# A change to a kernel

A Trainium2 kernel in raw Bass. Each change is traced through the code before it is run; then its result is given, and at the end why.

## The inputs

From the reference program:

~~~python
kernel_name = 'mk_gnn_resnorm_d1_gnn_r8_62e729'
~~~

The reference program's inputs, by name, type and shape:

~~~text
x: float32 [6250, 256]
src: int32 [200000]
dst: int32 [200000]
edge_attr_5: float32 [200000, 5]
node_type_19: int32 [6250]
L0_gnn_Wk: float32 [19, 256, 192]
L0_gnn_bk: float32 [19, 192]
L0_gnn_Wq: float32 [19, 256, 192]
L0_gnn_bq: float32 [19, 192]
L0_gnn_Wv: float32 [19, 256, 192]
L0_gnn_bv: float32 [19, 192]
L0_gnn_Wa: float32 [19, 512, 256]
L0_gnn_ba: float32 [19, 256]
L0_gnn_gamma: float32 [19, 256]
L0_gnn_beta: float32 [19, 256]
L0_gnn_w_time: float32 [32]
L0_gnn_b_time: float32 [32]
~~~

## The kernel

This version passes the check below. Parts that the changes do not touch are left out, as marked.

~~~python
import math
from contextlib import ExitStack
import numpy as np
import concourse.bass as bass
from concourse import mybir
F32 = mybir.dt.float32
BF16 = mybir.dt.bfloat16
F16 = mybir.dt.float16
I32 = mybir.dt.int32
ALU = mybir.AluOpType
ACT = mybir.ActivationFunctionType
AX = mybir.AxisListType.X
P = 128
# ... lines 14 to 17 left out
class Sizes:
    def __init__(self, x, dst, Wk, Wa, w_time):
        self.N, self.IN = x.shape
        self.E = dst.shape[0]
        self.T, _, self.PROJ = Wk.shape
        self.TD = w_time.shape[0]
        self.OUT = Wa.shape[1] // 2
        self.H = 4
# ... lines 26 to 29 left out
        self.NO = -(-self.N // P)
# ... lines 31 to 35 left out
        self.CE = self.E // P
        self.REST = self.E - self.CE * P
        self.SG = 16
        self.LN = self.SG // 2
        self.CT = -(-(self.CE + (self.REST > 0)) // (2 * self.SG)) * 2 * self.SG
        used = (self.E + self.NO * (2 * P - 1)) // (2 * P) * 2
        self.G = 8
        self.NT = -(-used // (2 * self.G)) * 2 * self.G
        self.TP = -(-used // P)
        self.SP = -(-used // self.TP)
# ... lines 46 to 53 stand in the diff
        self.ONE, self.OWN, self.LO, self.SRC, self.SLOT = 3, 4, 5, 6, 7
        self.SC = self.VW
        self.SLOTC = self.SC + self.H + 1
        self.RCW = self.SLOTC + 1
# ... lines 58 to 64 stand in the diff
    n = [0]
    def link(ins):
        n[0] += 1
        ins.then_inc(sem, 1)
        eng.wait_ge(sem, base + n[0])
    return link, n
def bc(ap, axis, count):
    shape = list(ap.shape)
    shape.insert(axis, count)
    return ap.unsqueeze(axis).broadcast_to(shape)
class Scope:
# ... lines 76 to 78 left out
    def sb(self, name, shape, dt=F32):
        return self.ctx.enter_context(self.nc.sbuf_tensor(f"{self.tag}_{name}", shape, dt))
    def pb(self, name, shape=(P, 512), dt=F32):
        return self.ctx.enter_context(self.nc.psum_tensor(f"{self.tag}_{name}", list(shape), dt))
    def sem(self, name):
        self.held.append(self.nc.alloc_semaphore(f"{self.tag}_{name}"))
        return self.held[-1]
# ... lines 86 to 90 left out
def constants(nc, k, S):
    with ExitStack() as ctx:
# ... lines 93 to 96 left out
        block = ctx.enter_context(nc.Block())
        @block.gpsimd
        def _(pool):
            link, _ = chain(pool, s_pool)
            link(nc.gpsimd.memset(k.ident[:], 0.0))
            link(nc.gpsimd.affine_select(out=k.ident[:], in_=k.ident[:], compare_op=ALU.not_equal, fill=1.0,
                                         base=0, pattern=[[-1, P]], channel_multiplier=1))
            link(nc.gpsimd.iota(ramp_i[:], pattern=[[1, P]], base=0, channel_multiplier=0))
            link(nc.gpsimd.memset(k.ones[:], 1.0))
            link(nc.gpsimd.affine_select(out=k.below[:], in_=k.ones[:], compare_op=ALU.is_gt, fill=0.0,
                                         base=0, pattern=[[1, P]], channel_multiplier=-1))
        @block.vector
        def _(dve):
            link, _ = chain(dve, s_dve)
            dve.wait_ge(s_pool, 3)
            link(nc.vector.tensor_copy(k.ident_b[:], k.ident[:]))
            link(nc.vector.tensor_copy(k.ramp[:], ramp_i[:]))
            link(nc.vector.tensor_copy(k.ramp16[:], bc(k.ramp[:], 2, 16)))
# ... lines 115 to 124 left out
def group_nodes(nc, k, S, ntype, slots, w, *params):
    T, NO, CN, NTT, N = S.T, S.NO, S.CN, S.NTT, S.N
    RN = N - CN * P
    per = 512 // NO
    parts = [(t, min(t + per, T)) for t in range(0, T, per)]
    with ExitStack() as ctx:
# ... lines 131 to 133 left out
        none = s.sb("none", [P, NTT], I32)
# ... lines 135 to 137 left out
        zero = s.sb("zero", [P, T * NO])
        st = s.sb("st", [P, 6, T])
# ... lines 140 to 143 left out
        inval = s.sb("inval", [P, NO])
# ... lines 145 to 148 left out
        s_ids, s_ty, s_none, s_in, s_n, s_dve, s_one, s_sum, s_addr, s_scat, s_out = [
            s.sem(n) for n in ("ids", "ty", "none", "in", "n", "dve", "one", "sum", "addr", "scat", "out")]
        block = ctx.enter_context(nc.Block())
        NIN = 16 * ((CN > 0) + (RN > 0))
        @block.sync
        def _(sp):
            sp.wait_ge(s_ty, 1)
            if CN:
                sp.dma_start(ty[:, 0:CN], ntype[0:CN * P].rearrange("(p c) -> p c", p=P)).then_inc(s_in, 16)
            if RN:
                sp.dma_start(ty[0:RN, CN:CN + 1], ntype[CN * P:N].unsqueeze(1)).then_inc(s_in, 16)
            sp.wait_ge(s_none, 1)
            sp.dma_start(slots.rearrange("(p c) o -> p (c o)", p=P), none[:]).then_inc(s_n, 16)
            sp.wait_ge(s_scat, 16 * NO)
            sp.dma_start(k.nodes[:], slots.rearrange("(p c) o -> p (c o)", p=P)).then_inc(s_out, 16)
            sp.wait_ge(s_out, 16)
        @block.scalar
        def _(act):
            projection_weights(nc, k, S, w, *params)
        @block.gpsimd
        def _(pool):
            last_slot = nc.gpsimd.to_reg(P * NTT - 1)
# ... lines 171 to 177 left out
            for c in range(NO):
                nc.gpsimd.indirect_dma_start(slots, bass.IndirectOffsetOnAxis(addr[:, c:c + 1], 0), ids[:, c:c + 1], None,
                                             bounds_check=last_slot, oob_is_err=False).then_inc(s_scat, 16)
            pool.wait_ge(s_scat, 16 * NO)
        @block.tensor
        def _(pe):
            pe.wait_ge(s_one, 1)
            for n, (a, b) in enumerate(parts):
                w = (b - a) * NO
                x = one[:, a:b, :].rearrange("p t c -> p (t c)")
                nc.tensor.matmul(pB[n][:, 0:w], k.below[:], x, start=True, stop=True)
                last = nc.tensor.matmul(pC[n][:, 0:w], k.ones[:], x, start=True, stop=True)
            last.then_inc(s_sum, 1)
# ... lines 191 to 232 left out
    _, types = nc.values_load_multi_w_load_instructions(
        k.ttype[0:1, bass.ds(n * S.B, S.B)], engines=[eng.engine], min_val=0, max_val=S.T - 1,
        skip_runtime_bounds_check_because="a tile's type")
# ... lines 236 to 243 left out
def project(nc, k, S, x, w, table, joint):
    H, DK, PROJ, T, KC, B, NBT, N, IN = S.H, S.DK, S.PROJ, S.T, S.KC, S.B, S.NBT, S.N, S.IN
    TAIL = PROJ - (H - 1) * DK
    WN, QO = S.TW, S.KW
    RB = 4
    RK = 3
    with ExitStack() as ctx:
# ... lines 251 to 257 left out
        s_wq, s_clr, s_xT, s_xTc, s_p, s_kv, s_turn, s_dve, s_x = [
            s.sem(n) for n in ("wq", "clr", "xT", "xTc", "p", "kv", "turn", "dve", "x")]
        s_g = [s.sem(f"g{h}") for h in range(RB)]
        s_sc = [s.sem(f"sc{h}") for h in range(RK)]
        block = ctx.enter_context(nc.Block())
        @block.sync
        def _(sp):
            sp.dma_start(joint[:, S.OUT:], x).then_inc(s_x, 16)
            for h in range(RK):
                sp.wait_ge(s_sc[h], 16 * B * ((NBT + RK - 1 - h) // RK))
            sp.wait_ge(s_x, 16)
        @block.gpsimd
        def _(pool):
            last_node = nc.gpsimd.to_reg(N - 1)
            def gathers(n):
# ... lines 273 to 275 left out
                for j in range(B):
                    nc.gpsimd.indirect_dma_start(xr[n % RB][:, j, :], None, x,
                                                 bass.IndirectOffsetOnAxis(k.nodes[:, n * B + j:n * B + j + 1], 0),
                                                 bounds_check=last_node, oob_is_err=False).then_inc(s_g[n % RB], 16)
# ... lines 280 to 285 left out
            for n in range(NBT):
                if n + RB - 1 < NBT:
                    gathers(n + RB - 1)
                for j in range(B):
                    pool.wait_ge(s_kv, n * B + j + 1)
                    pool.sem_inc(s_turn, 1)
                    nc.gpsimd.indirect_dma_start(table, bass.IndirectOffsetOnAxis(k.nodes[:, n * B + j:n * B + j + 1], 0), kv[n % RK][:, j, :], None,
                                                 bounds_check=last_node, oob_is_err=False).then_inc(s_sc[n % RK], 16)
# ... lines 294 to 322 left out
        def _(act):
            for n in range(NBT):
                for j in range(2):
                    act.wait_ge(s_xT, 2 * n + j + 1)
                    if n >= 2:
                        act.wait_ge(s_p, (n - 1) * B)
                    nc.scalar.activation(xT[n % 2][:, 2 * j:2 * j + 2, :], pT[n % 2][j][:], ACT.Copy).then_inc(s_xTc, 1)
        @block.vector
        def _(dve):
# ... lines 332 to 346 left out
            for n in range(NBT):
                types = tile_types(nc, k, S, nc.vector, n)
                if n >= RK:
                    dve.wait_ge(s_sc[n % RK], 16 * B * (n // RK))
                for j in range(B):
                    dve.wait_ge(s_p, n * B + j + 1)
                    nc.vector.tensor_tensor(kv[n % RK][:, j, :], pP[j][:, 0:WN], flat[:, bass.ds(types[j] * WN, WN)], ALU.add).then_inc(s_kv, 1)
def one_hots(nc, S, k, oh_lo, oh_hi, piece, ramp_hi, par, col):
    for d in range(2):
        nc.vector.tensor_tensor(oh_lo[:, par, d], bc(piece[:, d, 0, bass.ds(col, S.SG)], 1, P), k.ramp16[:], ALU.is_equal)
        last = nc.vector.tensor_tensor(oh_hi[:, par, d], bc(piece[:, d, 1, bass.ds(col, S.SG)], 1, S.NO), ramp_hi[:], ALU.is_equal)
    return last
def sort_edges(nc, k, S, src, dst, edge_attr, recs, otile1, bys):
# ... lines 360 to 366 stand in the diff
        ln = s.sb("ln", [P, CT, 3])
        ramp_hi = s.sb("ramp_hi", [P, NO, SG], BF16)
        oh_lo = s.sb("oh_lo", [P, 2, 2, P, SG], BF16)
        oh_hi = s.sb("oh_hi", [P, 2, 2, NO, SG], BF16)
        tri = s.sb("tri", [P, P])
# ... lines 372 to 381 stand in the diff
    assert TC <= 512
    with ExitStack() as ctx:
        s = Scope(nc, ctx, "count")
        raw = s.sb("raw", [P, 2, CT], I32)
        ea = s.sb("ea", [P, CT, 5])
        padrec = s.sb("padrec", [P, NT // 8, S.REC])
        zero = s.sb("zero", [P, LN * NO])
        hs = s.sb("hs", [P, 2, LN, NO])
        tot = s.sb("tot", [P, 2, NO])
        st = s.sb("st", [P, 5, NO])
        sti = s.sb("sti", [P, NO], I32)
        stc = s.sb("stc", [P, 2])
        ramp_ti = s.sb("ramp_ti", [NO, NT], I32)
# ... lines 395 to 407 stand in the diff
            s.sem(n) for n in ("in", "ea", "dve", "c", "oh", "h", "hc", "o", "oc", "ot", "rec", "pad", "prep")]
        block = ctx.enter_context(nc.Block())
        @block.sync
        def _(sp):
            sp.wait_ge(s_c, 1)
            for d, a in enumerate((dst, src)):
                sp.dma_start(raw[:, d, 0:CE], a[0:CE * P].rearrange("(p c) -> p c", p=P)).then_inc(s_in, 16)
                if REST:
                    sp.dma_start(raw[0:REST, d, CE:CE + 1], a[CE * P:].unsqueeze(1)).then_inc(s_in, 16)
            sp.wait_ge(s_c, 2)
            sp.dma_start(ea[:, 0:CE, :], edge_attr[0:CE * P, :].rearrange("(p c) f -> p c f", p=P)).then_inc(s_ea, 16)
            if REST:
                sp.dma_start(ea[0:REST, CE, :], edge_attr[CE * P:, :]).then_inc(s_ea, 16)
# ... lines 421 to 426 left out
            sp.dma_start(otile1, otile[1][:]).then_inc(s_pad, 16)
            sp.wait_ge(s_pad, 144)
        @block.scalar
        def _(act):
            act.wait_ge(s_ea, 32 if REST else 16)
            nc.scalar.activation(ln[:], ea[:, :, 0:3], ACT.Ln, bias=1.0)
        @block.gpsimd
# ... lines 434 to 440 stand in the diff
            for q in range(8):
                for off in (0, 16):
                    for t in range(4):
                        link(nc.gpsimd.affine_select(out=sel[:, q, :], in_=sel[:, q, :], compare_op=ALU.not_equal, fill=1.0,
                                                     base=-(q // 4 * 32 + off + q % 4 * 4 + t), pattern=[[0, P]], channel_multiplier=1))
            link(nc.gpsimd.memset(block4[:], 0.0))
            for r in range(0, 64, 4):
                link(nc.gpsimd.affine_select(out=block4[:], in_=block4[:], compare_op=ALU.not_equal, fill=1.0,
                                             base=-r, pattern=[[-1, 4], [0, P]], channel_multiplier=1))
        @block.vector
        def _(dve):
            link, _ = chain(dve, s_dve)
            nc.vector.memset(raw[:, :, CE:CT], 100 * P).then_inc(s_c, 1)
            nc.vector.memset(ea[:, CE:CT, :], 0.0).then_inc(s_c, 1)
            nc.vector.memset(zero[:], 0.0).then_inc(s_c, 1)
# ... lines 456 to 462 left out
            dve.wait_ge(s_in, 64 if REST else 32)
# ... lines 464 to 467 left out
            link(nc.vector.tensor_scalar(inval[:], own[:, 0, :], 100.0 * P, float(1 << 20), ALU.is_ge, ALU.mult))
            with dve.Fori(0, NG // 2) as i:
                for par in range(2):
                    dve.wait_ge(s_h, 2 * i + par)
                    one_hots(nc, S, k, oh_lo, oh_hi, piece, ramp_hi, par, (2 * i + par) * SG).then_inc(s_oh, 1)
            dve.wait_ge(s_h, NG + 1)
            for d in range(2):
# ... lines 475 to 483 stand in the diff
                link(nc.vector.tensor_scalar(sti[:], st[:, 4, :], float(2 * P - 1), None, ALU.add))
                link(nc.vector.tensor_scalar(sti[:], sti[:], 8, None, ALU.logical_shift_right))
                link(nc.vector.tensor_scalar(st[:, 1, :], sti[:], 2.0, None, ALU.mult))
                link(nc.vector.tensor_tensor_scan(st[:, 2, :], st[:, 1, :], zero[:, 0:NO], 0.0, ALU.add, ALU.add))
                link(nc.vector.tensor_tensor(st[:, 3, :], st[:, 2, :], st[:, 1, :], ALU.subtract))
                link(nc.vector.scalar_tensor_tensor(out=base[:, d, 0, :], in0=st[:, 3, :], scalar=float(P), in1=pO[0][:, 0:NO],
                                                    op0=ALU.mult, op1=ALU.add))
                for n in range(1, LN):
                    link(nc.vector.tensor_tensor(base[:, d, n, :], base[:, d, n - 1, :], hs[:, d, n - 1, :], ALU.add))
                link(nc.vector.tensor_tensor(junk[:], st[:, 3, :], k.ident[:, 0:NO], ALU.mult))
                link(nc.vector.tensor_reduce(stc[:, d:d + 1], junk[:], op=ALU.add, axis=AX))
# ... lines 495 to 513 stand in the diff
                    last = nc.vector.tensor_scalar(otile[d][0:1, n * TC:n * TC + w], pO[n][0:1, 0:w], -1.0, None, ALU.add)
                last.then_inc(s_hc, 1)
        @block.tensor
        def _(pe):
            pe.wait_ge(s_c, 3)
            nc.tensor.matmul(pH[0][:, 0:LN * NO], zero[:, 0:P], zero[:], start=True, stop=True)
            nc.tensor.matmul(pH[1][:, 0:LN * NO], zero[:, 0:P], zero[:], start=True, stop=True).then_inc(s_h, 1)
# ... lines 521 to 528 left out
            for d in range(2):
                pe.wait_ge(s_hc, d + 1)
                nc.tensor.matmul(pO[0][:, 0:NO], k.below[:], tot[:, d, :], start=True, stop=True)
                nc.tensor.matmul(pO[1][:, 0:NO], k.ones[:], tot[:, d, :], start=True, stop=True).then_inc(s_o, 1)
                pe.wait_ge(s_oc, d + 1)
                for n in range(4):
# ... lines 535 to 546 stand in the diff
        piece_g = s.sb("piece_g", [P, 2, P], BF16)
        rec = s.sb("rec", [P, 2, SG, REC])
        rows = s.sb("rows", [64, 2, 4, P], BF16)
        t_lo = s.sb("t_lo", [P, 2, LN, P], F16)
        whole = s.sb("whole", [P, 2, LO])
# ... lines 552 to 564 left out
        pL = [s.pb(f"pL{n}") for n in range(2)]
        s_stage, s_oh, s_rowp, s_rows, s_tps, s_tlo, s_l, s_selr, s_addr, s_link, s_turn, s_rec, s_whole = [
            s.sem(n) for n in ("stage", "oh", "rowp", "rows", "tps", "tlo", "l", "selr", "addr", "link", "turn", "rec", "whole")]
# ... lines 568 to 576 stand in the diff
                nc.scalar.activation(own_g[:, par], own[:, :, bass.ds(g * SG, SG)], ACT.Copy)
                nc.scalar.activation(piece_g[:, par, 0:4 * SG].rearrange("p (d a t) -> p d a t", d=2, a=2), piece[:, :, :, bass.ds(g * SG, SG)], ACT.Copy).then_inc(s_stage, 1)
            def transposed(n, u):
                act.wait_ge(s_tps, n + 1)
                nc.scalar.activation(t_lo[:, u % 2], pT[:], ACT.Copy).then_inc(s_tlo, 1)
            def counters(d, n):
                act.wait_ge(s_cnt[d], n + 1)
                nc.scalar.activation(whole[:, d, :], pC[d][:, 0:LO], ACT.Copy, scale=1.0 / 512, bias=MAGIC).then_inc(s_whole, 1)
                act.wait_ge(s_whole, 2 * n + d + 1)
                nc.scalar.activation(cur[:, d, 0, :], whole[:, d, :], ACT.Copy, scale=128.0, bias=-128.0 * MAGIC).then_inc(s_cur[d], 1)
# ... lines 587 to 589 left out
            for d in range(2):
                counters(d, 0)
            def body(g, par, i, more):
# ... lines 593 to 600 stand in the diff
                nc.scalar.activation(rec[:, par, :, S.SRC], own[:, 1, bass.ds(g * SG, SG)], ACT.Copy).then_inc(s_rec, 1)
                for u in range(U):
                    if u < U - 1:
# ... lines 604 to 661 left out
        def _(dve):
# ... lines 663 to 680 left out
            def body(g, par, i, more):
                link, n_link = chain(dve, s_link, g * PER)
                for u in range(U):
# ... lines 684 to 692 left out
                    if u == 1 and more:
                        dve.wait_ge(s_cnt[1], 2 * g + 1)
                        one_hots(nc, S, k, oh_lo, oh_hi, piece, ramp_hi, 1 - par, (g + 1) * SG).then_inc(s_oh, 1)
# ... lines 696 to 698 left out
                    nc.vector.tensor_tensor(prod[:, u % 2], pL[u % 2][:, 0:LO].rearrange("p (t o) -> p t o", t=LN),
                                            oh_hi[:, par, d, :, half * LN:(half + 1) * LN].rearrange("p o t -> p t o"),
                                            ALU.mult).then_inc(s_selr, 1)
                    dve.wait_ge(s_selr, n + 2)
                    last = nc.vector.tensor_reduce(found[:, par, d, half * LN:(half + 1) * LN], prod[:, u % 2], op=ALU.add, axis=AX)
                    if u == U - 1:
                        link(last)
                    low_parts(d, 2 * g + half + 1)
                link(nc.vector.scalar_tensor_tensor(out=slot_i[:], in0=found[:, par], scalar=4.0, in1=below[:, par], op0=ALU.mult, op1=ALU.add))
# ... lines 708 to 714 stand in the diff
            in_turns(dve, NG, body)
# ... lines 716 to 728 stand in the diff
                pool.sem_inc(s_turn, 1)
                for t in range(SG):
# ... lines 731 to 741 stand in the diff
    wb = s.sb("wb", [1, 2 * TD])
    bq = s.sb("bq", [1, F3])
    s_w, s_dve, s_blk = s.sem("w"), s.sem("dve"), s.sem("blk")
    block = s.ctx.enter_context(nc.Block())
    @block.sync
    def _(sp):
        sp.dma_start(wb[:, 0:TD], w_time.unsqueeze(0)).then_inc(s_w, 16)
        sp.dma_start(wb[:, TD:2 * TD], b_time.unsqueeze(0)).then_inc(s_w, 16)
        sp.wait_ge(s_blk, 1)
        for t in range(G):
            r = t * REC
            for word, col in ((0, 1), (1, 2), (2, 0)):
                sp.dma_start(blk[r + word:r + word + 1, t * F3 + col * TD:t * F3 + (col + 1) * TD], wb[:, 0:TD]).then_inc(s_w, 16)
            sp.dma_start(blk[r + S.ONE:r + S.ONE + 1, t * F3:(t + 1) * F3], bq[:]).then_inc(s_w, 16)
        sp.wait_ge(s_w, 32 + 64 * G)
    @block.vector
    def _(dve):
        link, _ = chain(dve, s_dve)
        link(nc.vector.memset(blk[:], 0.0))
        dve.wait_ge(s_w, 32)
        link(nc.vector.tensor_scalar(wb[:, 0:2 * TD], wb[:, 0:2 * TD], 1.0 / (2 * math.pi), None, ALU.mult))
        nc.vector.tensor_scalar(bq[:].rearrange("p (a b) -> p a b", a=3), bc(wb[:, TD:2 * TD], 1, 3), 0.25, None, ALU.add).then_inc(s_blk, 1)
# ... lines 764 to 767 left out
def exchange(nc, k, S, w_time, b_time, table, recs, spill, mid, runs, bys):
    NT, G, DK, PROJ, TD, H, NO, N, RC, REC = S.NT, S.G, S.DK, S.PROJ, S.TD, S.H, S.NO, S.N, S.RC, S.REC
    NS = NT // G
# ... lines 771 to 775 left out
    HG = G // 2
    XT = HG * F3
    RW = TD + S.TW + TD
    RQ = TD + S.KW
    R = 3
    PER = 12
    TAIL = NS - NS // PER * PER
    NOW = S.NOW
    assert TAIL >= 4
    with ExitStack() as ctx:
# ... lines 786 to 790 left out
        row = [s.sb(f"row{n}", [P, G, RW]) for n in range(R)]
        kc = [s.sb(f"kc{n}", [P, G, KE]) for n in range(2)]
        pb = [s.sb(f"pb{n}", [P, G, RC]) for n in range(R)]
        rec = [s.sb(f"rec{n}", [P, G, REC]) for n in range(4)]
        at = [s.sb(f"at{n}", [P, G, H + 1]) for n in range(2)]
        of = [s.sb(f"of{n}", [P, G], I32) for n in range(R)]
# ... lines 797 to 807 left out
        (s_tab, s_oh, s_ot, s_otc, s_gat, s_ev, s_own, s_att, s_dve, s_sco, s_clr, s_turn, s_lob, s_of, s_lt, s_ltc, s_sin, s_sinv, s_q) = [
            s.sem(n) for n in ("tab", "oh", "ot", "otc", "gat", "ev", "own", "att", "dve", "sco", "clr", "turn", "lob", "of",
                               "lt", "ltc", "sin", "sinv", "q")]
        s_u, s_tu, s_fr, s_as = [[s.sem(f"{n}{h}") for h in range(2)] for n in ("u", "tu", "fr", "as")]
        s_row, s_v, s_mid, s_fwd = [[s.sem(f"{n}{h}") for h in range(R)] for n in ("row", "v", "mid", "fwd")]
        s_rec = [s.sem(f"rec{h}") for h in range(4)]
        block = ctx.enter_context(nc.Block())
        recs_v = recs.rearrange("(p c) f -> p c f", p=P)
        NTAB = 16 * 3 * (1 + (NO > 1))
        def rounds(eng, step):
            with eng.Fori(0, NS // PER) as i:
                for j in range(PER):
                    step(PER * i + j, i, j, 4)
            for j in range(TAIL):
                step(NS - TAIL + j, NS // PER, j, TAIL - 1 - j)
        @block.sync
        def _(sp):
# ... lines 825 to 835 left out
            def step(n, i, j, left):
                h, q = ring(j, 2), ring(j, R)
                if left >= 4:
                    sp.wait_ge(s_own, n + 1)
                    records(n + 4, j + 4)
                sp.wait_ge(s_sinv, n + 1)
                sp.dma_start(spill[:, bass.ds(n * G, G), :], row[q][:, :, 0:2 * TD + PROJ]).then_inc(s_v[q], 16)
                sp.wait_ge(s_att, n + 1)
                sp.dma_start(runs[:, bass.ds(n * G, G), :], at[h][:]).then_inc(s_as[h], 16)
                sp.wait_ge(s_sco, n + 1)
                sp.dma_start(mid[:, bass.ds(n * G + NOW, S.LATER), :], pb[q][:, NOW:G, :]).then_inc(s_mid[q], 16)
# ... lines 847 to 853 left out
        def _(pool):
            last_node = nc.gpsimd.to_reg(N - 1)
            last_slot = nc.gpsimd.to_reg(P * S.NT - 1)
# ... lines 857 to 870 left out
            def step(n, i, j, left):
                if left >= 2:
                    pool.wait_ge(s_sco, n)
                    gathers(n + 2, i, j + 2)
                scatters(n, ring(j, R))
# ... lines 876 to 991 left out
            def step(n, i, j, left):
                if left >= 1:
                    angles(n + 1)
                    tiles = gathers(n + 1, j + 1)
                if left >= 2:
                    transposes(n + 2, i, j + 2)
                if left >= 1:
                    queries(n + 1, j + 1, tiles)
# ... lines 1000 to 1053 left out
def softmax(nc, k, S, d, att_d, keys, alpha_d, mid=None, bys=None):
    TP, SPn, H, NT2 = S.TP, S.SP, S.H, S.NT2
# ... lines 1056 to 1063 left out
        run = s.sb("run", [SPn, C + 1])
# ... lines 1065 to 1070 left out
        zero = s.sb("zero", [P, P])
        pE = s.pb("pE")
        pF = s.pb("pF")
        s_in, s_a, s_dve, s_sub, s_exp, s_c, s_t, s_e, s_f, s_k, s_x = [
            s.sem(n) for n in ("in", "a", "dve", "sub", "exp", "c", "t", "e", "f", "k", "x")]
# ... lines 1076 to 1078 left out
            s_pb, s_sc = [[s.sem(f"{n}{j}") for j in range(8)] for n in ("pb", "sc")]
        block = ctx.enter_context(nc.Block())
# ... lines 1081 to 1106 left out
        def _(pe):
            for f in range(2):
                pe.wait_ge(s_c, f + 1)
                nc.tensor.transpose(pE[0:H, f * P:f * P + SPn], ends[:, f, :], k.ident[0:SPn, 0:SPn]).then_inc(s_t, 1)
            for n in range(2):
                pe.wait_ge(s_c, 3 + n)
                nc.tensor.transpose(pE[0:H, 0:SPn], ends[:, 2, :], k.ident[0:SPn, 0:SPn]).then_inc(s_t, 1)
                pe.wait_ge(s_e, n + 1)
                src = carry[:, 0:SPn] if n % 2 == 0 else carry[:, 2:SPn + 2]
                nc.tensor.transpose(pF[0:SPn, 0:H], src, k.ident[0:H, 0:H]).then_inc(s_f, 1)
        @block.gpsimd
        def _(pool):
            if bys is not None:
                last_slot = nc.gpsimd.to_reg(P * S.NT - 1)
                for n in range(S.AHEAD):
                    pool.wait_ge(s_pb[n % 8], 16 * (n // 8 + 1))
                    pool.sem_inc(s_turn, 1)
                    for t in range(S.LATER):
                        forward(nc, S, pb[n % 8], t, bys, last_slot).then_inc(s_sc[n % 8], 16)
                for n in range(8):
                    pool.wait_ge(s_sc[n], 16 * S.LATER * (S.AHEAD // 8))
        @block.scalar
        def _(act):
            if bys is not None:
                for n in range(S.AHEAD):
                    if n >= 8:
                        act.wait_ge(s_sc[n % 8], 16 * S.LATER * (n // 8))
                    nc.scalar.dma_start(pb[n % 8][:], mid[:, n * S.G + S.NOW:(n + 1) * S.G, :]).then_inc(s_pb[n % 8], 16)
            for h in range(H):
                act.wait_ge(s_sub, h + 1)
                nc.scalar.activation(a[:, h, :], a[:, h, :], ACT.Exp, scale=SCALE).then_inc(s_exp, 1)
# ... lines 1138 to 1178 left out
def to_runs(nc, k, S, s, d, crd, keys, att_d, load=None):
    NT, H, NB = S.NT, S.H, S.NB
# ... lines 1181 to 1189 left out
    block = s.ctx.enter_context(nc.Block())
# ... lines 1191 to 1216 left out
        link, _ = chain(dve, s_dve)
# ... lines 1218 to 1238 left out
    def _(act):
        for n, bs in enumerate(keyed):
            act.wait_ge(s_kt, n + 1)
            for j, b in enumerate(bs):
                last = nc.scalar.activation(keyT[0:width(b), b, :], pK[n % 2][0:width(b), j, :], ACT.Copy)
            last.then_inc(s_kc, 1)
        for n, bs in enumerate(loads):
            act.wait_ge(s_t, n + 1)
            nc.scalar.activation(attT[:, bs[0]:bs[0] + len(bs), :], pA[n % 2][:, 0:len(bs), :], ACT.Copy).then_inc(s_c, 1)
def weights(nc, k, S, d, alpha_d, al, tiles=None, of=None):
    NB, H = S.NB, S.H
    with ExitStack() as ctx2:
# ... lines 1251 to 1254 left out
        block = ctx2.enter_context(nc.Block())
        loads = [list(range(b, min(b + 4, NB))) for b in range(0, NB, 4)]
        @block.sync
        def _(sp):
            sp.dma_start(alT[:], alpha_d.rearrange("(b t) h e -> (t h) b e", t=32)).then_inc(s_i, 16)
            if tiles is not None:
                sp.dma_start(tiles[:], of).then_inc(s_o, 16)
                sp.wait_ge(s_o, 16)
        @block.tensor
        def _(pe):
            pe.wait_ge(s_i, 16)
            for n, bs in enumerate(loads):
                if n >= 2:
                    pe.wait_ge(s_c, n - 1)
                for j, b in enumerate(bs):
                    last = nc.tensor.transpose(pA[n % 2][:, j, :], alT[:, b, :], k.ident[:])
                last.then_inc(s_t, 1)
        @block.scalar
        def _(act):
            for n, bs in enumerate(loads):
                act.wait_ge(s_t, n + 1)
                nc.scalar.activation(al[:, bs[0] * 32:(bs[-1] + 1) * 32, :].rearrange("p t h -> p (t h)"),
                                     pA[n % 2][:, 0:len(bs), :].rearrange("p b e -> p (b e)"), ACT.Copy).then_inc(s_c, 1)
def aggregate(nc, k, S, s2, d, rows_v, head, al, total, crd=None, mid=None, bys=None):
    NT, G, DK, H, VW, NO = S.NT, S.G, S.DK, S.H, S.VW, S.NO
    NS = NT // G
    AW = VW + H
    HG = G // 2
    row = [s2.sb(f"row{n}", [P, G, AW]) for n in range(4)]
    oh = [s2.sb(f"oh{n}", [P, G, P]) for n in range(2)]
    off = s2.sb("off", [P, G, P])
    neg = [s2.sb(f"neg{n}", [P, G]) for n in range(2)]
    den = s2.sb("den", [P, NO, H])
    pS = [s2.pb(f"pS{n}") for n in range(8)]
# ... lines 1289 to 1313 stand in the diff
            last_slot = nc.gpsimd.to_reg(P * S.NT - 1)
            with pool.Fori(0, (NS - SKIP) // 4) as i:
                for j in range(4):
                    pool.wait_ge(s_pb[j], 16 * (i + 1))
                    pool.sem_inc(s_turn, 1)
                    for t in range(S.LATER):
# ... lines 1320 to 1343 stand in the diff
            h = j % 2
            pe.wait_ge(s_oh, n + 1)
            pe.wait_ge(s_w, n + 1)
            pe.wait_ge(s_al, n + 1)
            for t in range(G):
                if t % 2 == 0:
                    pe.wait_ge(s_add, n * HG + t // 2 + 1)
                last = nc.tensor.matmul(pS[h * HG + t // 2][:, 0:AW], oh[h][:, t, :], row[j][:, t, :],
                                        start=(t % 2 == 0), stop=(t % 2 == 1))
                if t % 2:
                    last.then_inc(s_p, 1)
# ... lines 1355 to 1367 stand in the diff
            nc.scalar.activation(row[j][:, :, VW:AW], al[:, bass.ds(n * G, G), :], ACT.Copy).then_inc(s_al, 1)
            act.wait_ge(s_neg, n + 1)
            for t in range(G):
                last = nc.scalar.activation(off[:, t, :], k.ramp[:], ACT.Abs, bias=neg[h][:, t:t + 1])
# ... lines 1372 to 1381 stand in the diff
        nc.vector.memset(total[:], 0.0).then_inc(s_add, 2 * HG)
        def weigh(n, j, i):
            dve.wait_ge(s_v[j], 16 * (i + 1))
            r = row[j][:, :, head:head + H * DK].rearrange("p t (h f) -> p t h f", h=H)
            nc.vector.tensor_tensor(r, r, bc(al[:, bass.ds(n * G, G), :], 3, DK), ALU.mult).then_inc(s_w, 1)
        def add(n, j):
            _, tiles = nc.values_load_multi_w_load_instructions(
                k.otile[d][0:1, bass.ds(n * G, G)], engines=[nc.vector.engine], min_val=0, max_val=NO - 1,
                skip_runtime_bounds_check_because="an owner's tile")
            for q in range(HG):
                dve.wait_ge(s_p, (n + 1) * HG + q + 1)
                dve.wait_ge(s_add, n * HG + 2 * HG + q)
                o = total[:, bass.ds(tiles[2 * q] * AW, AW)]
                nc.vector.tensor_tensor(o, o, pS[(j % 2) * HG + q][:, 0:AW], ALU.add).then_inc(s_add, 1)
        def step(n, j, i, left):
            if left >= 1:
                weigh(n + 1, (j + 1) % 4, i + (j == 3))
            add(n, j)
# ... lines 1400 to 1402 left out
        link, _ = chain(dve, s_den)
# ... lines 1404 to 1415 left out
def store_sums(nc, k, S, total, joint, W, Wa):
    OUT, NO, N, OC = S.OUT, S.NO, S.N, S.OC
    AW = S.VW + S.H
# ... lines 1419 to 1423 left out
        block = ctx.enter_context(nc.Block())
        @block.sync
        def _(sp):
            if NO > 1:
                sp.dma_start(joint[0:(NO - 1) * P, 0:OUT].rearrange("(o p) f -> p o f", p=P),
                             t[:, 0:NO - 1, 0:OUT]).then_inc(s_o, 16)
            sp.dma_start(joint[(NO - 1) * P:N, 0:OUT], t[0:S.LAST, NO - 1, 0:OUT]).then_inc(s_o, 16)
            sp.wait_ge(s_o, 32 if NO > 1 else 16)
        @block.scalar
        def _(act):
            for c in range(OC):
                nc.scalar.dma_start(W[:, c], Wa[:, c * P:(c + 1) * P, :].rearrange("t p n -> p t n")).then_inc(s_w, 16)
                nc.scalar.dma_start(W2[:, c], Wa[:, OUT + c * P:OUT + (c + 1) * P, :].rearrange("t p n -> p t n")).then_inc(s_w, 16)
        @block.vector
        def _(dve):
            dve.wait_ge(s_w, 32 * OC)
            nc.vector.tensor_tensor(W, W, W2[:], ALU.add).then_inc(s_wr, 1)
            dve.wait_ge(s_wr, 1)
def output(nc, k, S, W, joint, ba, gamma, beta, out):
    T, OUT, IN, B, NBT, N, OC = S.T, S.OUT, S.IN, S.B, S.NBT, S.N, S.OC
    RB = 4
    with ExitStack() as ctx:
        s = Scope(nc, ctx, "out")
        par = s.sb("par", [P, T, 2 * IN])
        bias = s.sb("bias", [1, T, IN])
        row = [s.sb(f"row{n}", [P, B, OUT + IN]) for n in range(RB)]
# ... lines 1450 to 1463 left out
        s_par, s_b, s_clr, s_aT, s_aTc, s_p, s_y, s_z, s_link, s_m1, s_m2, s_q1, s_q2, s_var, s_root, s_turn = [
            s.sem(n) for n in ("par", "b", "clr", "aT", "aTc", "p", "y", "z", "link", "m1", "m2", "q1", "q2", "var", "root", "turn")]
        s_g = [s.sem(f"g{n}") for n in range(RB)]
        s_sc = [s.sem(f"sc{h}") for h in range(2)]
        block = ctx.enter_context(nc.Block())
        @block.sync
        def _(sp):
            sp.dma_start(bias[:], ba.unsqueeze(0)).then_inc(s_b, 16)
            for j, of in enumerate((gamma, beta)):
                sp.dma_start(par[:, :, j * IN:(j + 1) * IN], bc(of, 0, P)).then_inc(s_par, 16)
            for h in range(2):
                sp.wait_ge(s_sc[h], 16 * B * ((NBT + 1 - h) // 2))
        @block.gpsimd
        def _(pool):
            last_node = nc.gpsimd.to_reg(N - 1)
            def gathers(n):
# ... lines 1480 to 1482 left out
                for j in range(B):
                    nc.gpsimd.indirect_dma_start(row[n % RB][:, j, :], None, joint,
                                                 bass.IndirectOffsetOnAxis(k.nodes[:, n * B + j:n * B + j + 1], 0),
                                                 bounds_check=last_node, oob_is_err=False).then_inc(s_g[n % RB], 16)
# ... lines 1487 to 1492 left out
            for n in range(NBT):
# ... lines 1494 to 1497 left out
                for j in range(B):
                    nc.gpsimd.indirect_dma_start(out, bass.IndirectOffsetOnAxis(k.nodes[:, n * B + j:n * B + j + 1], 0), z[n % 2][:, j, :], None,
                                                 bounds_check=last_node, oob_is_err=False).then_inc(s_sc[n % 2], 16)
# ... lines 1501 to 1606 left out
def gnn_resnorm(nc, x, src, dst, edge_attr_5, node_type_19, Wk, bk, Wq, bq, Wv, bv, Wa, ba, gamma, beta, w_time, b_time, out):
    Scope.held = []
    S = Sizes(x, dst, Wk, Wa, w_time)
# ... lines 1610 to 1612 left out
    recs = nc.dram_tensor("recs", [P * S.NT, S.REC], F32, kind="Internal").ap()
    spill = nc.dram_tensor("spill", [P, S.NT, S.VW], F32, kind="Internal").ap()
    mid = nc.dram_tensor("mid", [P, S.NT, S.RC], F32, kind="Internal").ap()
    bys = nc.dram_tensor("bys", [P * S.NT, S.RC], F32, kind="Internal").ap()
    runs = nc.dram_tensor("runs", [P, S.NT, S.H + 1], F32, kind="Internal").ap()
    otile1 = nc.dram_tensor("otile1", [1, S.NT], I32, kind="Internal").ap()
# ... lines 1619 to 1621 left out
    with ExitStack() as ctx:
# ... lines 1623 to 1644 left out
        with ExitStack() as ctx2:
# ... lines 1646 to 1651 left out
            AW = S.VW + S.H
# ... lines 1653 to 1702 left out
~~~

## The check

Each version is built for the chip and then run in the instruction-level simulator with its race detector on. The run must end, and the outputs must be finite and agree with the reference within bounds. A version can fail by a data race, a semaphore race, a deadlock, NaN or inf, wrong values, a read of memory that it has not written, or a refusal by the build. The simulator fills memory that was never written with NaN and refuses most reads of bytes that still belong to an earlier tile. The race detector takes semaphore waits and drains, with what follows from them, as order. Queue order serves between TensorE's matmuls and transposes, except in the row-tile case below; on another engine it does not order a compute instruction's write after an earlier compute instruction's read, whatever the distance. It also counts as data races, when nothing orders them, two engines on one PSUM bank and 32-partition quadrant, reads included; two matmuls from different row tiles of one tiling mode into one bank and quadrant; and two Pool instructions in which different Q7 cores both read or both write the same 16 partitions, the cores being counted from each operand's start partition. A wait on an engine's compute instruction covers its earlier compute instructions. Most reads of SBUF or PSUM bytes last written under another tensor's name are refused, padding included.

## Change 1, to the kernel above

~~~diff
--- before.py
+++ after.py
@@ -46,8 +46,7 @@
         self.NB = -(-max(self.NT, self.SP * self.TP) // 32)
         self.NT2 = self.NB * 32
         self.VW = self.PROJ + 2 * self.TD
-        self.NPAD = self.NT * P - self.E
-        self.NPC = -(-self.NPAD // P)
+        self.FREE = self.NT - self.E // P
         self.KW = self.PROJ + self.TD
         self.TW = self.KW + self.DK + self.PROJ
         self.REC = 8
@@ -58,7 +57,6 @@
         self.NOW = 4
         self.LATER = self.G - self.NOW
         self.AHEAD = 16
-        self.LEAD = 32
         self.RC = -(-self.RCW // 8) * 8
         assert self.NT % 32 == 0
 def chain(eng, sem, base=0):
@@ -360,7 +358,7 @@
     CT, SG, NO = S.CT, S.SG, S.NO
     with ExitStack() as ctx:
         s = Scope(nc, ctx, "sort")
-        k.padslot = s.sb("padslot", [P, S.NPC], I32)
+        tails = s.sb("tails", [1, S.NO], I32)
         own = s.sb("own", [P, 2, CT])
         piece = s.sb("piece", [P, 2, 2, CT], BF16)
         inval = s.sb("inval", [P, CT])
@@ -372,10 +370,10 @@
         sel = s.sb("sel", [64, 8, P], BF16)
         block4 = s.sb("block4", [64, 4, P], BF16)
         base = s.sb("base", [P, 2, S.LN, NO])
-        count_owners(nc, k, S, src, dst, edge_attr, recs, otile1, own, piece, inval, ln, ramp_hi, oh_lo, oh_hi, tri, sel, block4, base)
-        place_edges(nc, k, S, recs, bys, own, piece, inval, ln, ramp_hi, oh_lo, oh_hi, tri, sel, block4, base)
-def count_owners(nc, k, S, src, dst, edge_attr, recs, otile1, own, piece, inval, ln, ramp_hi, oh_lo, oh_hi, tri, sel, block4, base):
-    CT, CE, REST, SG, NO, NT, NPC = S.CT, S.CE, S.REST, S.SG, S.NO, S.NT, S.NPC
+        count_owners(nc, k, S, src, dst, edge_attr, recs, otile1, tails, own, piece, inval, ln, ramp_hi, oh_lo, oh_hi, tri, sel, block4, base)
+        place_edges(nc, k, S, recs, bys, tails, own, piece, inval, ln, ramp_hi, oh_lo, oh_hi, tri, sel, block4, base)
+def count_owners(nc, k, S, src, dst, edge_attr, recs, otile1, tails, own, piece, inval, ln, ramp_hi, oh_lo, oh_hi, tri, sel, block4, base):
+    CT, CE, REST, SG, NO, NT = S.CT, S.CE, S.REST, S.SG, S.NO, S.NT
     NG = CT // SG
     LN = S.LN
     TC = -(-NT // 4)
@@ -395,13 +393,6 @@
         ge = s.sb("ge", [NO, NT])
         otile = [k.otile[0], s.sb("otile1", [1, NT], I32)]
         junk = s.sb("junk", [P, NO])
-        pad_i = s.sb("pad_i", [P, NPC], I32)
-        pad = s.sb("pad", [P, NPC])
-        pad_off = s.sb("pad_off", [P, NPC])
-        pad_s = s.sb("pad_s", [P, NPC])
-        pad_ge = s.sb("pad_ge", [P, NPC, NO])
-        pad_l = s.sb("pad_l", [P, NPC], I32)
-        pad_h = s.sb("pad_h", [P, NPC], I32)
         pH = [s.pb(f"pH{d}") for d in range(2)]
         pO = [s.pb(f"pO{n}") for n in range(4)]
         s_in, s_ea, s_dve, s_c, s_oh, s_h, s_hc, s_o, s_oc, s_ot, s_rec, s_pad, s_prep = [
@@ -434,7 +425,6 @@
         def _(pool):
             link, _ = chain(pool, s_prep)
             link(nc.gpsimd.iota(ramp_ti[:], pattern=[[1, NT]], base=0, channel_multiplier=0))
-            link(nc.gpsimd.iota(pad_i[:], pattern=[[P, NPC]], base=0, channel_multiplier=1))
             link(nc.gpsimd.affine_select(out=tri[:], in_=k.ones[:], compare_op=ALU.is_gt, fill=0.0,
                                          base=0, pattern=[[-1, P]], channel_multiplier=1))
             link(nc.gpsimd.memset(sel[:], 0.0))
@@ -475,9 +465,6 @@
                 last = nc.vector.tensor_copy(hs[:, d].rearrange("p l o -> p (l o)"), pH[d][:, 0:LN * NO])
             link(last)
             nc.vector.tensor_reduce(tot[:], hs[:].rearrange("p d l o -> p d o l"), op=ALU.add, axis=AX).then_inc(s_hc, 1)
-            dve.wait_ge(s_prep, 2)
-            link(nc.vector.tensor_copy(pad[:], pad_i[:]))
-            link(nc.vector.tensor_scalar(pad_off[:], pad[:], float(S.NPAD), float(1 << 20), ALU.is_ge, ALU.mult))
             for d in range(2):
                 dve.wait_ge(s_o, d + 1)
                 link(nc.vector.tensor_copy(st[:, 4, :], pO[1][:, 0:NO]))
@@ -495,19 +482,7 @@
                 dve.wait_ge(s_prep, 1)
                 nc.vector.tensor_scalar(ge[:], ramp_ti[:], stc[0:NO, d:d + 1], None, ALU.is_ge).then_inc(s_oc, 1)
                 if d:
-                    link(nc.vector.tensor_tensor_scan(st[:, 2, :], st[:, 4, :], zero[:, 0:NO], 0.0, ALU.add, ALU.add))
-                    link(nc.vector.tensor_tensor(st[:, 2, :], st[:, 2, :], st[:, 4, :], ALU.subtract))
-                    link(nc.vector.scalar_tensor_tensor(out=st[:, 1, :], in0=st[:, 3, :], scalar=float(P), in1=st[:, 2, :],
-                                                        op0=ALU.mult, op1=ALU.subtract))
-                    link(nc.vector.tensor_tensor(pad_ge[:], bc(pad[:], 2, NO), bc(st[:, 1, :], 1, NPC), ALU.is_ge))
-                    link(nc.vector.tensor_tensor(pad_ge[:], pad_ge[:], bc(st[:, 4, :], 1, NPC), ALU.mult))
-                    link(nc.vector.tensor_reduce(pad_s[:], pad_ge[:], op=ALU.add, axis=AX))
-                    link(nc.vector.tensor_tensor(pad_h[:], pad_s[:], pad[:], ALU.add))
-                    link(nc.vector.tensor_scalar(pad_l[:], pad_h[:], P - 1, None, ALU.bitwise_and))
-                    link(nc.vector.tensor_scalar(pad_h[:], pad_h[:], 7, None, ALU.logical_shift_right))
-                    link(nc.vector.scalar_tensor_tensor(out=pad_l[:], in0=pad_l[:], scalar=float(NT), in1=pad_h[:],
-                                                        op0=ALU.mult, op1=ALU.add))
-                    link(nc.vector.tensor_tensor(k.padslot[:], pad_l[:], pad_off[:], ALU.add))
+                    link(nc.vector.tensor_scalar(tails[:], st[0:1, 2, :], -2.0, 0.0, ALU.add, ALU.max))
                 dve.wait_ge(s_ot, d + 1)
                 for n in range(4):
                     w = min(TC, NT - n * TC)
@@ -535,12 +510,11 @@
                     w = min(TC, NT - n * TC)
                     last = nc.tensor.matmul(pO[n][0:1, 0:w], k.ones[0:NO, 0:1], ge[:, n * TC:n * TC + w], start=True, stop=True)
                 last.then_inc(s_ot, 1)
-def place_edges(nc, k, S, recs, bys, own, piece, inval, ln, ramp_hi, oh_lo, oh_hi, tri, sel, block4, base):
+def place_edges(nc, k, S, recs, bys, tails, own, piece, inval, ln, ramp_hi, oh_lo, oh_hi, tri, sel, block4, base):
     CT, SG, NO, NT, REC, LN = S.CT, S.SG, S.NO, S.NT, S.REC, S.LN
     NG = CT // SG
     U = 4
     LO = LN * NO
-    assert S.NPC > NG
     with ExitStack() as ctx:
         s = Scope(nc, ctx, "place")
         own_g = s.sb("own_g", [P, 2, 2, SG])
@@ -568,9 +542,21 @@
         s_b, s_eq, s_cnt, s_cur, s_low = [[s.sem(f"{n}{d}") for d in range(2)] for n in ("b", "eq", "cnt", "cur", "low")]
         s_scat = [s.sem(f"scat{p}") for p in range(2)]
         none = s.sb("none", [P, S.RC])
-        pad_at = s.sb("pad_at", [P, 2, 1], I32)
-        s_none, s_pads = s.sem("none"), s.sem("pads")
+        s_none, s_clear = s.sem("none"), s.sem("clear")
         block = ctx.enter_context(nc.Block())
+        @block.sync
+        def _(sp):
+            rows_of = bys.rearrange("(p c) f -> p c f", p=P)
+            sp.wait_ge(s_none, 2)
+            sp.dma_start(rows_of[:, NT - S.FREE:NT, :], bc(none[:], 1, S.FREE)).then_inc(s_clear, 16)
+            for o in range(0, NO, 7):
+                n = min(7, NO - o)
+                _, at = nc.values_load_multi_w_load_instructions(
+                    tails[0:1, o:o + n], engines=[nc.sync.engine], min_val=0, max_val=NT - 2,
+                    skip_runtime_bounds_check_because="an owner's last tiles")
+                for c in at:
+                    sp.dma_start(rows_of[:, bass.ds(c, 2), :], bc(none[:], 1, 2)).then_inc(s_clear, 16)
+            sp.wait_ge(s_clear, 16 * (NO + 1))
         @block.scalar
         def _(act):
             def stage(g, par):
@@ -593,8 +579,7 @@
                 if more:
                     act.wait_ge(s_addr, g + 1)
                     stage(g + 1, 1 - par)
-                act.wait_ge(s_scat[par], i * (16 * (SG + 1)))
-                nc.scalar.activation(pad_at[:, par, :], k.padslot[:, bass.ds(g, 1)], ACT.Copy)
+                act.wait_ge(s_scat[par], i * (16 * SG))
                 nc.scalar.activation(rec[:, par, :, 0:3], ln[:, bass.ds(g * SG, SG), :], ACT.Copy)
                 nc.scalar.activation(rec[:, par, :, S.OWN], own[:, 0, bass.ds(g * SG, SG)], ACT.Copy)
                 nc.scalar.activation(rec[:, par, :, S.LO], piece[:, 0, 0, bass.ds(g * SG, SG)], ACT.Copy)
@@ -708,7 +693,7 @@
                 nc.vector.tensor_scalar(slot_l[:], slot_i[:], P - 1, None, ALU.bitwise_and)
                 link(nc.vector.tensor_scalar(slot_i[:], slot_i[:], 7, None, ALU.logical_shift_right))
                 link(nc.vector.scalar_tensor_tensor(out=slot[:], in0=slot_l[:], scalar=float(NT), in1=slot_i[:], op0=ALU.mult, op1=ALU.add))
-                dve.wait_ge(s_scat[par], i * (16 * (SG + 1)))
+                dve.wait_ge(s_scat[par], i * (16 * SG))
                 link(nc.vector.tensor_tensor(addr[:, par], slot[:], bc(inval[:, bass.ds(g * SG, SG)], 1, 2), ALU.add))
                 nc.vector.tensor_copy(rec[:, par, :, S.SLOT].bitcast(I32), addr[:, par, 1, :]).then_inc(s_addr, 1)
                 assert n_link[0] == PER, n_link
@@ -716,13 +701,6 @@
         @block.gpsimd
         def _(pool):
             last_slot = nc.gpsimd.to_reg(P * NT - 1)
-            def pad(at, sem):
-                nc.gpsimd.indirect_dma_start(bys, bass.IndirectOffsetOnAxis(at, 0), none[:], None,
-                                             bounds_check=last_slot, oob_is_err=False).then_inc(sem, 16)
-            pool.wait_ge(s_none, 2)
-            pool.sem_inc(s_turn, 1)
-            for n in range(NG, S.NPC):
-                pad(k.padslot[:, n:n + 1], s_pads)
             def body(g, par, i, more):
                 pool.wait_ge(s_rec, g + 1)
                 pool.wait_ge(s_addr, g + 2)
@@ -731,11 +709,9 @@
                     nc.gpsimd.indirect_dma_start(recs, bass.IndirectOffsetOnAxis(addr[:, par, 0, t:t + 1], 0),
                                                  rec[:, par, t, :], None, bounds_check=last_slot,
                                                  oob_is_err=False).then_inc(s_scat[par], 16)
-                pad(pad_at[:, par, :], s_scat[par])
             in_turns(pool, NG, body)
-            pool.wait_ge(s_pads, 16 * (S.NPC - NG))
             for par in range(2):
-                pool.wait_ge(s_scat[par], (NG // 2) * 16 * (SG + 1))
+                pool.wait_ge(s_scat[par], (NG // 2) * 16 * SG)
 def angle_table(nc, k, S, s, w_time, b_time, blk):
     G, TD, REC = S.G, S.TD, S.REC
     F3 = 3 * TD
@@ -1289,25 +1265,19 @@
     s_v = [s2.sem(f"v{n}") for n in range(4)]
     s_w, s_p, s_add, s_oh, s_neg, s_off, s_den, s_al, s_x = [s2.sem(n) for n in ("w", "p", "add", "oh", "neg", "off", "den", "al", "x")]
     block = s2.ctx.enter_context(nc.Block())
-    ONLY = S.LEAD if bys is not None else 0
     SKIP = S.AHEAD if bys is not None else 0
-    BOTH = NS - ONLY - SKIP if bys is not None else 0
     if bys is not None:
         pb = [s2.sb(f"pb{n}", [P, S.LATER, S.RC]) for n in range(4)]
         s_pb, s_sc = [[s2.sem(f"{n}{j}") for j in range(4)] for n in ("pb", "sc")]
         s_turn = s2.sem("turn")
-    def rounds(eng, step, middle=None):
-        if BOTH:
-            with eng.Fori(0, BOTH // 4) as i:
-                for j in range(4):
-                    step(4 * i + j, j, i, 5)
-        if middle is not None:
-            middle()
-        with eng.Fori(BOTH // 4, NS // 4 - 1) as i:
+    def rounds(eng, step):
+        with eng.Fori(0, NS // 4 - 1) as i:
             for j in range(4):
                 step(4 * i + j, j, i, 4)
         for j in range(4):
             step(NS - 4 + j, j, NS // 4 - 1, 3 - j)
+    def load(eng, n, j):
+        eng.dma_start(row[j][:, :, 0:VW], rows_v[:, bass.ds(n * G, G), 0:VW]).then_inc(s_v[j], 16)
     @block.gpsimd
     def _(pool):
         if bys is not None:
@@ -1320,24 +1290,25 @@
                         forward(nc, S, pb[j], t, bys, last_slot).then_inc(s_sc[j], 16)
     @block.sync
     def _(sp):
-        def passed(n, j, i):
-            sp.wait_ge(s_sc[j], 16 * S.LATER * i)
-            sp.dma_start(pb[j][:], mid[:, bass.ds(n * G + S.NOW, S.LATER), :]).then_inc(s_pb[j], 16)
+        for n in range(2 if bys is not None else 4):
+            load(nc.sync, n, n)
         if bys is not None:
-            with sp.Fori(0, ONLY // 4) as i:
+            with sp.Fori(0, (NS - SKIP) // 4) as i:
                 for j in range(4):
-                    passed(4 * i + j + SKIP, j, i)
-        def load(n, j):
-            sp.dma_start(row[j][:, :, 0:VW], rows_v[:, bass.ds(n * G, G), 0:VW]).then_inc(s_v[j], 16)
-        for n in range(4):
-            load(n, n)
-        def step(n, j, i, left):
-            if left >= 4:
-                sp.wait_ge(s_p, (n + 2) * HG)
-                load(n + 4, j)
-            if left >= 5:
-                passed(n + SKIP + ONLY, j, i + ONLY // 4)
-        rounds(sp, step)
+                    sp.wait_ge(s_sc[j], 16 * S.LATER * i)
+                    sp.dma_start(pb[j][:], mid[:, bass.ds((4 * i + j + SKIP) * G + S.NOW, S.LATER), :]).then_inc(s_pb[j], 16)
+            v = bys.rearrange("(p c) f -> p c f", p=P)
+            for j in range(4):
+                sp.wait_ge(s_sc[j], 16 * S.LATER * ((NS - SKIP) // 4))
+            for a in range(0, NT, NT // 8):
+                sp.dma_start(crd[:, a:a + NT // 8, :], v[:, a:a + NT // 8, S.SC:S.SC + H + 1]).then_inc(s_x, 16)
+            sp.wait_ge(s_x, 16 * 8)
+        else:
+            def step(n, j, i, left):
+                if left >= 4:
+                    sp.wait_ge(s_p, (n + 2) * HG)
+                    load(nc.sync, n + 4, j)
+            rounds(sp, step)
     @block.tensor
     def _(pe):
         def step(n, j, i, left):
@@ -1355,13 +1326,6 @@
         rounds(pe, step)
     @block.scalar
     def _(act):
-        def scores_back():
-            if bys is not None:
-                v = bys.rearrange("(p c) f -> p c f", p=P)
-                for j in range(4):
-                    act.wait_ge(s_sc[j], 16 * S.LATER * ((NS - SKIP) // 4))
-                for a in range(0, NT, NT // 8):
-                    nc.scalar.dma_start(crd[:, a:a + NT // 8, :], v[:, a:a + NT // 8, S.SC:S.SC + H + 1]).then_inc(s_x, 16)
         def step(n, j, i, left):
             h = j % 2
             nc.scalar.activation(neg[h][:], k.lo[:, bass.ds(n * G, G)], ACT.Copy, scale=-1.0).then_inc(s_neg, 1)
@@ -1372,10 +1336,10 @@
             last.then_inc(s_off, 1)
             act.wait_ge(s_off, n + 1)
             act.wait_ge(s_p, n * HG)
+            if bys is not None and left >= 2:
+                load(nc.scalar, n + 2, (j + 2) % 4)
             nc.scalar.activation(oh[h][:], off[:], ACT.Relu, bias=1.0, scale=-1.0).then_inc(s_oh, 1)
-        rounds(act, step, scores_back)
-        if bys is not None:
-            act.wait_ge(s_x, 16 * 8)
+        rounds(act, step)
     @block.vector
     def _(dve):
         nc.vector.memset(den[:], 0.0).then_inc(s_p, HG)
~~~

### Trace

1. Hunks in order.
- `Sizes`: `NPAD`/`NPC` become `FREE = NT - E // P`, and `LEAD` goes.
- `sort_edges`: `k.padslot` becomes `tails` [1, NO] int32, passed to both stages.
- `count_owners`: the pad buffers, the second `iota`, the `s_prep` 2 wait and eleven DVE ops go. One op writes `tails`.
- `place_edges`: `pad_at`, `s_pads` and the `NPC > NG` assert go. `s_clear` and a sync program that writes `none` into `bys` appear.
- `s_scat` counts change from 16*(SG+1) to 16*SG on ACT, DVE and Pool. Pool loses its pad scatters and one `sem_inc(s_turn, 1)`.
- `aggregate`: `rounds` is a single loop. With `bys`, sync does two row loads, all `mid` loads and the `crd` loads, and ACT does the row loads from n=2 on.

2. `s_prep`. The chain was ramp_ti=1, pad_i=2, tri=3; now it is ramp_ti=1, tri=2. The printed wait that remains, `dve.wait_ge(s_prep, 1)`, guards `ramp_ti[:]`, which is still the first link. `tri`, `sel` and `block4` are used by the next stage, in a later block. The shift does no harm.

3. `tails`. For d=1, `st[:, 2, :]` holds the scan of `st[:, 1, :]`, the inclusive end in tiles. The removed code overwrote st 2 later; nothing does now. The op is `tensor_scalar(tails[:], st[0:1, 2, :], -2.0, 0.0, ALU.add, ALU.max)`: partition 0, fp32 to int32, legal on DVE, linked. `pO[1]` comes from `k.ones`, so every partition, 0 included, has the totals. With counts 300, 0, 200 the pair counts are 2, 0, 1, the tiles are 4, 0, 2, the ends are 4, 4, 6 and `tails` = 2, 2, 4. An empty first owner gives max(-2, 0) = 0. The upper bound is end-2 <= NT-2, matching `max_val=NT - 2`.

4. Are all unfilled slots cleared? An owner's edges fill its positions contiguously, and its padding is at most 255 slots, so it lies in its last two tiles. Tiles past the total T up to NT are free, and T >= E/P >= E // P, so `NT - FREE = E // P` starts no later than T. Coverage is complete. Values go to `bys` through `none[:]` after `sp.wait_ge(s_none, 2)`, the wait Pool used before. Later forwards into `bys` are in other blocks, after `sp.wait_ge(s_clear, 16 * (NO + 1))`: 1+NO DMAs, an exact count.

5. Are the clearing DMAs disjoint from one another? The first writes `rows_of[:, NT - S.FREE:NT, :]`, tiles E//P..NT-1. Each later one writes `rows_of[:, bass.ds(c, 2), :]`. For the last non-empty owner c = T-2, so it writes T-2 and T-1. Tile T-1 lies in the first range whenever T-1 >= E//P. T is a sum of 2*ceil(cnt/256), each owner rounding up by about one tile on average, so T-E//P is around NO. Only exact multiples of 256 for every owner would avoid it, and their sum, 200000, is not one. The last owner's tail, and usually those of owners shortly before it, therefore lie inside tiles already named by the first DMA. Empty owners would duplicate a pair as well.

6. What orders those writes? Between the first `dma_start` and the loop no wait on `s_clear` stands. The only wait is at the end. All are on the sync queue. The Trainium skill's DMA page states that two DMAs through one queue are started in order but their writes are not ordered; only the full completion semaphore orders them. So two writes to the same DRAM bytes of `bys` are unordered. The bytes are identical (a broadcast of `none`), so values would be right, but a detector that takes only waits as order sees write against write. The register loads between them read `tails` and wait on no DMA.

7. Would the first DMA have finished by then? It moves 128*FREE rows of RC floats, and `values_load` of seven words is short. Several later DMAs are issued while it is in flight. Even when it has landed, no semaphore carries that order.

8. `s_scat`. Pool now issues SG scatters per body, each 16. ACT and DVE wait `i * (16 * SG)` per parity, and the end waits `(NG // 2) * 16 * SG`. All agree. The removed `sem_inc(s_turn, 1)` stood before the extra pads; the body keeps its own. Any waiter on `s_turn` would be in left-out lines, and none is printed.

9. ACT row loads. At step n ACT has `act.wait_ge(s_p, n * HG)`. `s_p` starts with HG from the `den` memset, so n*HG means step n-2's matmuls are done. `load(nc.scalar, n + 2, (j + 2) % 4)` overwrites slot (n-2)%4. Trips: n=0 fills row[2], n=1 row[3], n=2 row[0] after step 0's matmuls, at s_p >= 2*HG. A middle n=9 fills row[3] with 11 after step 7. Last: left=3 loads NS-2, left=2 loads NS-1, and left 1, 0 load nothing. DVE `weigh` of n-2 precedes its matmul through `s_w`. `s_v[j]` gets its next 16 only after the earlier was consumed. ACT's copy of `al` touches columns VW:AW, apart from 0:VW. This closes.

10. Deadlock there? Load n+2 needs step n-2, and step n-2 needs loads up to n-1 (DVE weighs n+1 before adding n). No cycle.

11. Sync with `bys`. The `mid` loads run i=0..(NS-SKIP)/4-1, waiting `s_sc[j] >= 16*LATER*i`, matching Pool's `s_pb[j] >= 16*(i+1)`. Then all four `s_sc` totals are waited before the eight `crd` reads, and `s_x` reaches 128 before the block ends. `bys` is fully written by clears and forwards. These are sound.

12. Weighing. The counts, coverage and ring in `aggregate` hold. The remaining fault is the overlap of the block clear with the owners' last tiles, and any repeated tails, in `bys` with no wait between. It holds on every schedule that the inputs give. The forecast is a data race on `bys` in `place_edges`; the doubt is whether same-queue DMA writes at register offsets are compared. If they are not, the version should pass.

Verdict before the run: it fails with a data race (chance of passing: 40 in 100).

### Result

The version failed with a data race.

~~~text
RaceCondition: Single-core race (core 0)
WRITE(bys) without proper synchronization with prior op WRITE(bys) that updates place_clear to 16, but this WRITE only waited on place_clear >= 0. Both are SDMA packets (numbered per (queue, engine) ring, over the whole run, in the order their producers registered them): prior is packets on HWDGE queue of SP (qSPDynamicHW) engines 0,1,2,3,4,5,6,7,8,9,10,11,12,13,14,15 (#20 on engine 0); current is packets on HWDGE queue of SP (qSPDynamicHW) engines 0,1,2,3,4,5,6,7,8,9,10,11,12,13,14,15 (#68 on engine 0): same ring (engine 0), but no packet from #20 up to (not including) #68 carries DMB or WB,  [cut]
Prior Instruction I-3602 :  SP DMACopy wait:S[place_none]>=2 out=[dt.float32@bys_set+412368:[[439296, 128], [264, 102], [1, 264]]] in=[dt.float32@place_none_set:[[264, 128], [0, 102], [1, 264]]] queue=qSPDynamicHW mode=Copy oob_is_err=True cce_op=AluOpType.bypass single_packet=False ant_dge_precooked=True  update:S[place_clear]+=16
Current Instruction I-3947 :  SP DMACopy out=[dt.float32@bys_set:R[SP_tmp_3945][[439296, 128], [264, 2], [1, 264]], R64[SP_bcreg1_lo:SP_bcreg1_hi]] in=[dt.float32@place_none_set:[[264, 128], [0, 2], [1, 264]], R64[SP_bcreg1_lo:SP_bcreg1_hi]] queue=qSPDynamicHW mode=Copy oob_is_err=True cce_op=AluOpType.bypass single_packet=False ant_dge_precooked=True  update:S[place_clear]+=16
~~~

## Trying a fix

Step 6 of the trace found it: prior I-3602 is the block clear of 102 tiles, raising `place_clear` to 16; current I-3947 is a two-tile clear that waited for nothing. Every clear after the first needs the preceding count, because tails can overlap each other as well as the block.

~~~diff
--- before.py
+++ after.py
@@ -555,5 +555,6 @@
                     tails[0:1, o:o + n], engines=[nc.sync.engine], min_val=0, max_val=NT - 2,
                     skip_runtime_bounds_check_because="an owner's last tiles")
-                for c in at:
+                for q, c in enumerate(at):
+                    sp.wait_ge(s_clear, 16 * (o + q + 1))
                     sp.dma_start(rows_of[:, bass.ds(c, 2), :], bc(none[:], 1, 2)).then_inc(s_clear, 16)
             sp.wait_ge(s_clear, 16 * (NO + 1))
~~~

Before tail number `o + q`, one block clear and `o + q` tails have been issued, so the wait for 16 * (o + q + 1) asks for exactly their completions and the last wait stays 16 * (NO + 1). No clear overlaps another, and no circular wait arises. The remaining risk is a fault in a later block that this race hid, in the reordered row loads or the `crd` reads; the printed counts there close. Chance of passing: 87 in 100.

The patched version passed the check.

The run confirms that the missing waits on `s_clear` were the fault and that no other stops this version; it was not run on a chip. The patch cures it, giving up the overlap in time even of clears that share no bytes. "waited for nothing" is false: the queue had waited for `place_none` 2, but for no count of `place_clear`. "Every clear after the first needs" is too wide: the two-tile pairs of non-empty owners are disjoint.

## Why change 1 failed

The rule comes from the checker and agrees with the Trainium skill's DMA page: a later write on the same queue and engine is not ordered after an earlier one by its place there, and equal data is no excuse. A wait on the full completion count supplies the order. Before the change, the scatters through `k.padslot` gave each padding slot its own row of `bys` and dropped the surplus, so no two clears met.

On a chip the bytes would match: both sources are the same partition's `none` row, and the closing wait on `16 * (NO + 1)` covers all. By the code only the checker objects (not run on a chip).

The trace in hindsight. The forecast before the first run was right. Steps 5 and 6 decided it. Step 1 is false in "eleven DVE ops go": eleven go under `if d:` and two more, the copy to `pad` and `pad_off`, before the loop, thirteen in all. Step 7's claim that the register load is short is a guess and carries nothing. Step 8 leaves `s_turn` to left-out lines. The result settles the doubt of step 12: same-queue DMA writes at register offsets are compared. The findings of steps 8 to 11 fit the patched version, which keeps those lines and passed.

To carry over. When scattered clears are replaced by one block DMA plus DMAs at computed offsets, work out whether the ranges can overlap, and look for a wait on the completion count between each overlapping pair, even on one queue and even with equal data.
